# A change to a kernel

A Trainium2 kernel in raw Bass. Each change is traced through the code before it is run; then its result is given, and at the end why.

## The inputs

The reference program's inputs, by name, type and shape:

~~~text
x: float32 [32, 32, 512]
itok_B_0_23: int32 [32]
itok_B_0_2: int32 [32]
L0_cond_W: float32 [512, 512]
L0_cond_b: float32 [512]
L0_cond_lora_As: float32 [32, 512, 16]
L0_cond_lora_Bs: float32 [32, 16, 512]
L0_attn_Wq: float32 [512, 512]
L0_attn_Wk: float32 [512, 128]
L0_attn_Wv: float32 [512, 128]
L0_attn_Wo: float32 [512, 512]
L0_attn_cos: float32 [512, 16]
L0_attn_sin: float32 [512, 16]
L0_cond2_W: float32 [512, 512]
L0_cond2_lora_A: float32 [5, 512, 32]
L0_cond2_lora_B_w: float32 [512, 32]
L0_ffn_router_w: float32 [4, 512]
L0_ffn_A: float32 [4, 16, 512]
L0_ffn_B: float32 [4, 512, 16]
~~~

## The kernel

This version passes the check below. Parts that the changes do not touch are left out, as marked.

~~~python
from contextlib import ExitStack
import numpy as np
import concourse.bass as bass
from concourse import mybir
F32 = mybir.dt.float32
F32R = mybir.dt.float32r
I32 = mybir.dt.int32
ALU = mybir.AluOpType
ACT = mybir.ActivationFunctionType
AX = mybir.AxisListType
P = 128
B, T, D = 32, 32, 512
KT = D // P
G = 4
SEQ = B // G
TOK = SEQ * T
TT = TOK // P
HD, NG, PH = 16, 8, 4
R1, R2 = 16, 32
SLOTS, LABELS = 32, 5
E, R = 4, 16
EW = E * R + E
PAIRS = SEQ // 2
NEG = -3.0e38
ACT_SLOTS = 2
C_ID, C_ROT, C_CAUSAL, C_KG, C_SLOT, C_LABEL, C_VG, C_TRI, C_N = 0, 128, 256, 288, 296, 304, 308, 324, 340
# ... lines 27 to 43 left out
def program(nc, x, slot_ids, label_ids, cW, cb, lA, lB, wq, wk, wv, wo, cos, sin, w2, a2, bw, rw, fA, fB, consts, out):
    ctx = ExitStack()
    with ctx:
        def sb(name, shape, dt=F32):
            return ctx.enter_context(nc.sbuf_tensor(name, shape, dt))
        def sem(name):
            return ctx.enter_context(nc.semaphore(name))
        K = sb("K", [P, C_N])
# ... lines 52 to 54 left out
        WT = [sb(f"WT{i}", [P, KT, D], F32R) for i in "hl"]
# ... lines 56 to 65 left out
        RA = sb("RA", [EW, D])
        RAT = sb("RAT", [P, KT, EW])
        RT = sb("RT", [P, KT, EW])
# ... lines 69 to 71 left out
        BT = sb("BT", [E * R, D])
# ... lines 73 to 75 left out
        CS = sb("CS", [P, 2, T])
# ... lines 77 to 97 left out
        PT = sb("PT", [P, 2, 2, 2, P])
        cT = [sb(f"cT{i}", [P, PH, SEQ, T], F32R) for i in "hl"]
        xres = sb("xres", [P, TT, D])
        x1 = sb("x1", [P, TT, D])
# ... lines 102 to 105 left out
        mid = sb("mid", [P, TT, EW])
        m1 = sb("m1", [P, TT])
        lm = sb("lm", [P, TT, E])
        gt = sb("gt", [P, TT, E, E])
        eq = sb("eq", [P, TT, E, E])
        rk = sb("rk", [P, TT, E])
        le = sb("le", [P, TT, E])
        gw = sb("gw", [P, TT, E])
        gs = sb("gs", [P, TT])
        gr = sb("gr", [P, TT])
        gate = sb("gate", [P, TT, E])
        mg = sb("mg", [P, TT, P])
        mgT = sb("mgT", [E * R, TT, P])
        bank = [ctx.enter_context(nc.psum_tensor(f"bank{i}", [P, 512], F32)) for i in range(8)]
        FR, SMALL, SC, PTB, CTX, OUT = bank[0:2], bank[2], bank[3:5], bank[5], bank[6], bank[7]
        TB = [OUT, PTB]
        d_ids, d_K, d_cs, d_W, d_b, d_q, d_k, d_v, d_o, d_w2, d_bw, d_ra, d_bf = map(
            sem, "d_ids d_K d_cs d_W d_b d_q d_k d_v d_o d_w2 d_bw d_ra d_bf".split())
        d_x, d_slot, d_xres, d_a2, d_out = map(sem, "d_x d_slot d_xres d_a2 d_out".split())
# ... lines 125 to 131 left out
        rotk_ps, rotq_ps, k_sin, q_sin, k_cos, q_cos, k_rope, q_rope, kbd_sb, vr_ps, vbd_sb = map(
            sem, "rotk_ps rotq_ps k_sin q_sin k_cos q_cos k_rope q_rope kbd_sb vr_ps vbd_sb".split())
        sc_ps, masked, maxed, shifted, exped, summed, recip, normed, pt_ps, pt_sb, ctx_ps, ctx_sb = map(
            sem, "sc_ps masked maxed shifted exped summed recip normed pt_ps pt_sb ctx_ps ctx_sb".split())
        wo_ps, x1_sb, x1T_ps, x1T_sb, low_ps, low_sb, mid_ps, mid_sb = map(
            sem, "wo_ps x1_sb x1T_ps x1T_sb low_ps low_sb mid_ps mid_sb".split())
        g_step, g_exp, g_mid, mgT_ps, mgT_sb, dl_ps, fin_sb = map(
            sem, "g_step g_exp g_mid mgT_ps mgT_sb dl_ps fin_sb".split())
        ident = K[:, C_ID:C_ID + P]
        rot = K[:, C_ROT:C_ROT + P]
        xg = x.rearrange("(g t p) s d -> g p t (s d)", g=G, p=4) if False else x
        def load_slots(eng, g, seqs=range(SEQ)):
            for s in seqs:
                slot = eng.value_load(ids[0:1, 0, bass.ds(g * SEQ + s, 1)], min_val=0, max_val=SLOTS - 1)
# ... lines 146 to 151 left out
        def _(sp):
            xf = x.rearrange("(g t s) u d -> g t (s u) d", g=G, t=TT)
            of = out.rearrange("(g t s) u d -> g t (s u) d", g=G, t=TT)
            def load_x(g):
                for t in range(TT):
                    sp.dma_start(xin[:, t, :], xf[bass.ds(g, 1), t].rearrange("a p d -> p (a d)")).then_inc(d_x, 16)
            def load_labels(g):
                for s in range(SEQ):
                    label = sp.value_load(ids[0:1, 1, bass.ds(g * SEQ + s, 1)], min_val=0, max_val=LABELS - 1)
                    sp.dma_start(A2n[:, s].rearrange("p k r -> p (k r)"),
                                 a2[bass.ds(label, 1)].rearrange("a (p k) r -> p (a k r)", k=KT)).then_inc(d_a2, 16)
            def load_xres(g):
                for t in range(TT):
                    sp.dma_start(xres[:, t, :], xf[bass.ds(g, 1), t].rearrange("a p d -> p (a d)")).then_inc(d_xres, 16)
            def front_loads(g):
                sp.wait_ge(xT_ps, 2 * g)
                load_x(g)
                sp.wait_ge(A1_l, g)
                sp.wait_ge(y_ps, 2 * g)
                load_slots(sp, g)
            def back_loads(g):
                sp.wait_ge(x1_sb, TT * g)
                load_xres(g)
                sp.wait_ge(a2_laid, g)
                load_labels(g)
            def store(g):
                sp.wait_ge(fin_sb, TT * (g + 1))
                for t in range(TT):
                    sp.dma_start(of[bass.ds(g, 1), t].rearrange("a p d -> p (a d)"), x1[:, t, :]).then_inc(d_out, 16)
            sp.dma_start(ids[:, 0], slot_ids.rearrange("(a b) -> a b", a=1)).then_inc(d_ids, 16)
            sp.dma_start(ids[:, 1], label_ids.rearrange("(a b) -> a b", a=1)).then_inc(d_ids, 16)
            load_x(0)
            sp.dma_start(bias[:], cb.rearrange("(c p) -> p c", p=P), allow_slow_non_contiguous=True).then_inc(d_b, 16)
            sp.wait_ge(d_ids, 32)
            load_slots(sp, 0, range(ACT_SLOTS, SEQ))
# ... lines 187 to 190 left out
            sp.dma_start(RA[0:E * R], fA.rearrange("e r d -> (e r) d")).then_inc(d_ra, 16)
            sp.dma_start(RA[E * R:EW], rw).then_inc(d_ra, 16)
            sp.wait_ge(WT_l, KT)
            sp.dma_start(W2[:], w2.rearrange("(c p) i -> p c i", p=P)).then_inc(d_w2, 16)
# ... lines 195 to 203 left out
            with sp.Fori(0, G - 2) as g:
                front_loads(g + 2)
                back_loads(g + 1)
                store(g)
            back_loads(G - 1)
            store(G - 2)
            store(G - 1)
            sp.wait_ge(d_out, 16 * TT * G)
        @block.scalar
        def _(act):
            act.dma_start(K[:], consts).then_inc(d_K, 16)
            for c in range(KT):
                act.dma_start(Wn[:, c], cW[P * c:P * (c + 1)]).then_inc(d_W, 16)
            act.dma_start(Wqn[:], wq.rearrange("(c p) n -> p c n", p=P)).then_inc(d_q, 16)
            act.wait_ge(d_ids, 32)
            load_slots(act, 0, range(ACT_SLOTS))
            def copy(dst, src):
                return nc.scalar.copy(dst, src)
            def lay_adapters(g):
                act.wait_ge(d_slot, 16 * 2 * SEQ * (g + 1))
                if not (isinstance(g, int) and g == 0):
                    act.wait_ge(h_ps, g)
                copy(A1[0][:].rearrange("p k s r -> p s k r"), A1n[:]).then_inc(a1_laid, 1)
            def lay_labels(g):
                act.wait_ge(d_a2, 16 * SEQ * (g + 1))
                if not (isinstance(g, int) and g == 0):
                    act.wait_ge(low_ps, TT * g)
                copy(A2[:].rearrange("p k s r -> p s k r"), A2n[:]).then_inc(a2_laid, 1)
            def x_cols(g):
                for h in range(2):
                    act.wait_ge(xT_ps, 2 * g + h + 1)
                    copy(xT[0][:, 2 * h:2 * h + 2].rearrange("p k t -> p (k t)"), FR[h][:]).then_inc(xT_sb, 1)
            def y_cols(g, h):
                act.wait_ge(y_ps, 2 * g + h + 1)
                for c in (2 * h, 2 * h + 1):
                    nc.scalar.activation(yT[:, c, :], FR[h][:, (c % 2) * TOK:(c % 2 + 1) * TOK], ACT.Identity,
                                         bias=bias[:, c:c + 1]).then_inc(y_sb, 1)
            def q_cols(g, h):
                act.wait_ge(q_ps, 2 * g + h + 1)
                copy(qk[:, 2 * h:2 * h + 2].rearrange("p k t -> p (k t)"), FR[h][:]).then_inc(q_sb, 1)
            def kv_cols(g):
                act.wait_ge(kv_ps, g + 1)
                copy(qk[:, PH, :], SMALL[:, 0:TOK]).then_inc(kv_sb, 1)
                copy(v[:].rearrange("p t n -> p (t n)"), SMALL[:, TOK:2 * TOK]).then_inc(kv_sb, 1)
            def exp(g, j):
                act.wait_ge(shifted, PAIRS * g + j + 1)
                nc.scalar.activation(ex[:, j].rearrange("p a b -> p (a b)"), sm[:, j % 2].rearrange("p a b -> p (a b)"),
                                     ACT.Exp, scale=HD ** -0.5).then_inc(exped, 1)
            def pt_copy(g, j):
                act.wait_ge(pt_ps, PAIRS * g + j + 1)
                copy(PT[:, j % 2].rearrange("p a b c -> p (a b c)"), PTB[:]).then_inc(pt_sb, 1)
            def ctx_copy(g, j):
                act.wait_ge(ctx_ps, PAIRS * g + j + 1)
                copy(cT[0][:, :, 2 * j:2 * j + 2, :].rearrange("p h s t -> p s h t"),
                     CTX[:, 0:2 * P].rearrange("p (s h t) -> p s h t", s=2, h=PH)).then_inc(ctx_sb, 1)
            def x1_cols(g, t):
                act.wait_ge(x1T_ps, TT * g + t + 1)
                copy(x1T[:, t].rearrange("p k n -> p (k n)"), TB[t][:]).then_inc(x1T_sb, 1)
            def gate_exp(g):
                act.wait_ge(g_step, 10 * g + 2)
                nc.scalar.activation(le[:].rearrange("p t e -> p (t e)"), lm[:].rearrange("p t e -> p (t e)"),
                                     ACT.Exp).then_inc(g_exp, 1)
            def mgT_copy(g):
                for t in range(TT):
                    act.wait_ge(mgT_ps, TT * g + t + 1)
                    copy(mgT[:, t], TB[t][0:E * R, 0:P]).then_inc(mgT_sb, 1)
            def both(a, b, first=False):
                if a is not None:
                    lay_adapters(a)
                    x_cols(a)
                if first:
                    y_cols(a, 0)
                    exp(b, 0)
                    exp(b, 1)
                else:
                    exp(b, 0)
                    gate_exp(b - 1)
                    if a is not None:
                        y_cols(a, 0)
                    exp(b, 1)
                    mgT_copy(b - 1)
                if a is not None:
                    y_cols(a, 1)
                pt_copy(b, 0)
                ctx_copy(b, 0)
                exp(b, 2)
                lay_labels(b)
                pt_copy(b, 1)
                ctx_copy(b, 1)
                exp(b, 3)
                if a is not None:
                    q_cols(a, 0)
                pt_copy(b, 2)
                ctx_copy(b, 2)
                if a is not None:
                    q_cols(a, 1)
                pt_copy(b, 3)
                ctx_copy(b, 3)
                if a is not None:
                    kv_cols(a)
                x1_cols(b, 0)
                x1_cols(b, 1)
            x_cols(0)
            for k in range(KT):
                act.wait_ge(w_ps, k + 1)
                copy(WT[0][:, k], bank[3 + k][:]).then_inc(WT_h, 1)
            lay_adapters(0)
            act.wait_ge(d_b, 16)
            y_cols(0, 0)
            y_cols(0, 1)
            q_cols(0, 0)
            q_cols(0, 1)
            kv_cols(0)
            act.wait_ge(w_ps, KT + 2)
            copy(RAT[:].rearrange("p c n -> p (c n)"), OUT[:, 0:KT * EW]).then_inc(w_sb, 1)
            act.wait_ge(d_o, 16 * NG)
            for h in range(PH):
                copy(Wo[0][:, h], Won[:, h]).then_inc(Wo_h, 1)
            act.wait_ge(w_ps, KT + 3)
            copy(RT[:].rearrange("p c n -> p (c n)"), PTB[:, 0:KT * EW]).then_inc(w_sb, 1)
            copy(C4[:], PTB[:, KT * EW:(KT + 1) * EW]).then_inc(w_sb, 1)
            act.wait_ge(w_ps, KT + 4)
            nc.scalar.mul(BT[:].rearrange("q (p k) -> q k p", k=KT),
                          CTX[0:E * R].rearrange("q (k p) -> q k p", k=KT), 4.0).then_inc(w_sb, 1)
            both(1, 0, first=True)
            with act.Fori(1, G - 1) as g:
                both(g + 1, g)
            both(None, G - 1)
            gate_exp(G - 1)
            mgT_copy(G - 1)
        @block.gpsimd
        def _(pool):
            def adapters_rest(g):
                pool.wait_ge(a1_laid, g + 1)
                if not (isinstance(g, int) and g == 0):
                    pool.wait_ge(h_ps, g)
                nc.gpsimd.tensor_tensor(A1[1][:].rearrange("p k s r -> p s k r"), A1n[:],
                                        A1[0][:].bitcast(F32).rearrange("p k s r -> p s k r"), ALU.subtract).then_inc(A1_l, 1)
            def norm(g, j):
                pool.wait_ge(recip, PAIRS * g + j + 1)
                nc.gpsimd.tensor_tensor(ex[:, j], ex[:, j],
                                        ri[:, j, :, None].broadcast_to((P, 2 * NG, T)), ALU.mult).then_inc(normed, 1)
            def times_cos(dst, src, n):
                return nc.gpsimd.tensor_tensor(dst, src, CS[:, 0, None, :].broadcast_to((P, n, T)), ALU.mult)
            def q_times_cos(g, h):
                pool.wait_ge(q_sb, 2 * g + h + 1)
                s = slice(2 * h, 2 * h + 2)
                times_cos(qkc[:, s].rearrange("p h (s t) -> p (h s) t", t=T),
                          qk[:, s].rearrange("p h (s t) -> p (h s) t", t=T), 2 * SEQ).then_inc(q_cos, 1)
            def k_times_cos(g):
                pool.wait_ge(kv_sb, 2 * g + 1)
                times_cos(qkc[:, PH].rearrange("p (s t) -> p s t", t=T),
                          qk[:, PH].rearrange("p (s t) -> p s t", t=T), SEQ).then_inc(k_cos, 1)
            def k_sum(g):
                pool.wait_ge(k_sin, g + 1)
                pool.wait_ge(k_cos, g + 1)
                nc.gpsimd.tensor_tensor(kr[:], qkc[:, PH], qks[:, PH], ALU.add).then_inc(k_rope, 1)
            def q_sum(g, h):
                pool.wait_ge(q_sin, 2 * g + h + 1)
                pool.wait_ge(q_cos, 2 * g + h + 1)
                s = slice(2 * h, 2 * h + 2)
                nc.gpsimd.tensor_tensor(qr[:, :, s, :].rearrange("p s h t -> p h s t"),
                                        qkc[:, s].rearrange("p h (s t) -> p h s t", t=T),
                                        qks[:, s].rearrange("p h (s t) -> p h s t", t=T), ALU.add).then_inc(q_rope, 1)
            def k_blocks(g, j):
                if j == 0:
# ... lines 370 to 399 left out
        def _(dve):
            V = nc.vector
            def x_rest(g):
                for h in range(2):
                    dve.wait_ge(xT_sb, 2 * g + h + 1)
                    V.tensor_tensor(xT[1][:, 2 * h:2 * h + 2].rearrange("p k t -> p (k t)"), FR[h][:],
                                    xT[0][:, 2 * h:2 * h + 2].bitcast(F32).rearrange("p k t -> p (k t)"),
                                    ALU.subtract).then_inc(xT_l, 1)
            def y_split(g, h):
                for c in (2 * h, 2 * h + 1):
                    dve.wait_ge(y_sb, KT * g + c + 1)
                    V.tensor_copy(yS[0][:, c], yT[:, c]).then_inc(yT_h, 1)
                    dve.wait_ge(yT_h, KT * g + c + 1)
                    V.tensor_tensor(yS[1][:, c], yT[:, c], yS[0][:, c].bitcast(F32), ALU.subtract).then_inc(yT_l, 1)
            def ctx_rest(g, j):
                dve.wait_ge(ctx_sb, PAIRS * g + j + 1)
                V.tensor_tensor(cT[1][:, :, 2 * j:2 * j + 2, :].rearrange("p h s t -> p s h t"),
                                CTX[:, 0:2 * P].rearrange("p (s h t) -> p s h t", s=2, h=PH),
                                cT[0][:, :, 2 * j:2 * j + 2, :].bitcast(F32).rearrange("p h s t -> p s h t"),
                                ALU.subtract).then_inc(cT_l, 1)
            def adapter_mask(g):
                dve.wait_ge(h_ps, g + 1)
                V.tensor_tensor(hT[:].rearrange("p (s t) -> p s t", t=T), SMALL[:, 0:TOK].rearrange("p (s t) -> p s t", t=T),
                                K[:, C_SLOT:C_SLOT + SEQ, None].broadcast_to((P, SEQ, T)), ALU.mult).then_inc(h_sb, 1)
            def shift(g, j):
                dve.wait_ge(sc_ps, PAIRS * g + j + 1)
                V.tensor_tensor(sm[:, j % 2], SC[j % 2][:].rearrange("p (a s) -> p a s", s=T),
                                K[:, None, C_CAUSAL:C_CAUSAL + T].broadcast_to((P, 2 * NG, T)), ALU.add).then_inc(masked, 1)
                dve.wait_ge(masked, PAIRS * g + j + 1)
                V.tensor_reduce(mx[:, j], sm[:, j % 2], AX.X, ALU.max).then_inc(maxed, 1)
                dve.wait_ge(maxed, PAIRS * g + j + 1)
                V.tensor_tensor(sm[:, j % 2], sm[:, j % 2], mx[:, j, :, None].broadcast_to((P, 2 * NG, T)),
                                ALU.subtract).then_inc(shifted, 1)
            def sums(g, j):
                dve.wait_ge(exped, PAIRS * g + j + 1)
                V.tensor_reduce(su[:, j], ex[:, j], AX.X, ALU.add).then_inc(summed, 1)
                dve.wait_ge(summed, PAIRS * g + j + 1)
                V.reciprocal(ri[:, j], su[:, j]).then_inc(recip, 1)
            def times_sin(dst, src, n):
                return V.tensor_tensor(dst, src, CS[:, 1, None, :].broadcast_to((P, n, T)), ALU.mult)
            def k_times_sin(g):
                dve.wait_ge(rotk_ps, g + 1)
                times_sin(qks[:, PH].rearrange("p (s t) -> p s t", t=T),
                          SMALL[:, 0:TOK].rearrange("p (s t) -> p s t", t=T), SEQ).then_inc(k_sin, 1)
            def q_times_sin(g, h):
                dve.wait_ge(rotq_ps, 2 * g + h + 1)
                times_sin(qks[:, 2 * h:2 * h + 2].rearrange("p h (s t) -> p (h s) t", t=T),
                          FR[h][:].rearrange("p (a t) -> p a t", t=T), 2 * SEQ).then_inc(q_sin, 1)
            def v_blocks(g, t):
                dve.wait_ge(vr_ps, TT * g + t + 1)
                for half in range(2):
                    V.tensor_tensor(Vbd[:, half, 4 * t:4 * t + 4].rearrange("p s (g d) -> p s g d", d=HD),
                                    SMALL[:].rearrange("p (s g d) -> p s g d", s=4, d=HD),
                                    K[:, None, C_VG + NG * half:C_VG + NG * (half + 1), None].broadcast_to((P, 4, NG, HD)),
                                    ALU.mult).then_inc(vbd_sb, 1)
            def residual(g, t):
                dve.wait_ge(wo_ps, TT * g + t + 1)
                dve.wait_ge(d_xres, 16 * (TT * g + TT))
                if not (isinstance(g, int) and g == 0):
                    dve.wait_ge(d_out, 16 * TT * g)
                V.tensor_tensor(x1[:, t], TB[t][:], xres[:, t], ALU.add).then_inc(x1_sb, 1)
            def label_mask(g, t):
                dve.wait_ge(low_ps, TT * g + t + 1)
                V.tensor_tensor(lT[:, t].rearrange("p (s t) -> p s t", t=T), TB[t][:, 0:P].rearrange("p (s t) -> p s t", t=T),
                                K[:, C_LABEL:C_LABEL + 4, None].broadcast_to((P, 4, T)), ALU.mult).then_inc(low_sb, 1)
            def gates(g):
                def step(n, ins):
                    ins.then_inc(g_step, 1)
                    dve.wait_ge(g_step, 10 * g + n)
                for t in range(TT):
                    dve.wait_ge(mid_ps, TT * g + t + 1)
                    V.tensor_copy(mid[:, t], TB[t][:, 0:EW]).then_inc(mid_sb, 1)
                dve.wait_ge(mid_sb, TT * g + TT)
                lg = mid[:, :, E * R:EW]
                of_j, of_e = lg[:, :, None, :].broadcast_to((P, TT, E, E)), lg[:, :, :, None].broadcast_to((P, TT, E, E))
                step(1, V.tensor_reduce(m1[:], lg, AX.X, ALU.max))
                step(2, V.tensor_tensor(lm[:], lg, m1[:, :, None].broadcast_to((P, TT, E)), ALU.subtract))
                step(3, V.tensor_tensor(eq[:], of_j, of_e, ALU.is_equal))
                step(4, V.tensor_tensor(eq[:], eq[:], K[:, None, C_TRI:C_TRI + E * E].rearrange("p a (e j) -> p a e j", e=E)
                                        .broadcast_to((P, TT, E, E)), ALU.mult))
                step(5, V.tensor_tensor(gt[:], of_j, of_e, ALU.is_gt))
                step(6, V.tensor_tensor(gt[:], gt[:], eq[:], ALU.add))
                step(7, V.tensor_reduce(rk[:], gt[:], AX.X, ALU.add))
                dve.wait_ge(g_exp, g + 1)
                step(8, V.scalar_tensor_tensor(out=gw[:], in0=rk[:], scalar=1.5, in1=le[:], op0=ALU.is_lt, op1=ALU.mult))
                step(9, V.tensor_reduce(gs[:], gw[:], AX.X, ALU.add))
                step(10, V.reciprocal(gr[:], gs[:]))
                V.tensor_tensor(gate[:], gw[:], gr[:, :, None].broadcast_to((P, TT, E)), ALU.mult).then_inc(g_mid, 1)
                dve.wait_ge(g_mid, (TT + 1) * g + 1)
                for t in range(TT):
                    V.tensor_tensor(mg[:, t, 0:E * R].rearrange("p (e r) -> p e r", e=E), mid[:, t, 0:E * R].rearrange("p (e r) -> p e r", e=E),
                                    gate[:, t, :, None].broadcast_to((P, E, R)), ALU.mult).then_inc(g_mid, 1)
            def finish(g):
                for n, t in enumerate((1, 0)):
                    dve.wait_ge(dl_ps, TT * g + n + 1)
                    V.tensor_tensor(x1[:, t], TB[t][:], x1[:, t], ALU.add).then_inc(fin_sb, 1)
            def both(a, b, first=False):
                if a is not None:
                    x_rest(a)
                if not first:
                    shift(b, 0)
                if a is not None:
                    adapter_mask(a)
                if first:
                    shift(b, 0)
                else:
                    gates(b - 1)
                shift(b, 1)
                sums(b, 0)
                if a is not None:
                    y_split(a, 0)
                sums(b, 1)
                if not first:
                    finish(b - 1)
                if a is not None:
                    y_split(a, 1)
                shift(b, 2)
                ctx_rest(b, 0)
                sums(b, 2)
                shift(b, 3)
                ctx_rest(b, 1)
                sums(b, 3)
                ctx_rest(b, 2)
                ctx_rest(b, 3)
                if a is not None:
                    k_times_sin(a)
                residual(b, 0)
                if a is not None:
                    q_times_sin(a, 0)
                    q_times_sin(a, 1)
                residual(b, 1)
                if a is not None:
                    v_blocks(a, 0)
                label_mask(b, 0)
                if a is not None:
                    v_blocks(a, 1)
                label_mask(b, 1)
            V.memset(mg[:], 0.0)
            x_rest(0)
            for k in range(KT):
                dve.wait_ge(WT_h, k + 1)
                V.tensor_tensor(WT[1][:, k], bank[3 + k][:], WT[0][:, k].bitcast(F32), ALU.subtract).then_inc(WT_l, 1)
            dve.wait_ge(d_K, 16)
            V.tensor_copy(spread[:], ident.rearrange("p (s t) -> p s t", s=4)[:, :, None, :].broadcast_to((P, 4, 4, T))).then_inc(spread_laid, 1)
            dve.wait_ge(d_q, 16)
            for c in range(KT):
# ... lines 546 to 548 left out
                V.tensor_tensor(Wq[1][:, c].rearrange("p h (g d) -> p h g d", g=NG), wide,
                                Wq[0][:, c].bitcast(F32).rearrange("p h (g d) -> p h g d", g=NG), ALU.subtract).then_inc(wq_laid, 1)
            adapter_mask(0)
            dve.wait_ge(d_cs, 32)
            V.tensor_copy(cs8[:], cs[:, :, None, :].broadcast_to((T, 2, NG, HD))).then_inc(cs_laid, 1)
            y_split(0, 0)
            y_split(0, 1)
# ... lines 556 to 559 left out
            dve.wait_ge(Wk_h, 1)
            V.tensor_tensor(Wk[1][:], Wkn[:], Wk[0][:].bitcast(F32), ALU.subtract).then_inc(Wk_l, 1)
            dve.wait_ge(d_bw, 16)
            V.tensor_copy(Bw4[:], Bw[:, :, None, :].broadcast_to((P, KT, 4, R2))).then_inc(bw_laid, 1)
            dve.wait_ge(d_bf, 16)
            V.tensor_copy(Bk[:], Bf[:].rearrange("p e k r -> p k e r")).then_inc(bf_laid, 1)
            dve.wait_ge(q_sb, 2)
            V.tensor_tensor(qkc[:, 2:4].rearrange("p h (s t) -> p (h s) t", t=T), qk[:, 2:4].rearrange("p h (s t) -> p (h s) t", t=T),
                            CS[:, 0, None, :].broadcast_to((P, 2 * SEQ, T)), ALU.mult).then_inc(q_cos, 1)
            k_times_sin(0)
            q_times_sin(0, 0)
# ... lines 571 to 573 left out
            for h in range(PH):
                dve.wait_ge(Wo_h, h + 1)
                V.tensor_tensor(Wo[1][:, h], Won[:, h], Wo[0][:, h].bitcast(F32), ALU.subtract).then_inc(Wo_l, 1)
            both(1, 0, first=True)
            with dve.Fori(1, G - 1) as g:
                both(g + 1, g)
            both(None, G - 1)
            gates(G - 1)
            finish(G - 1)
        @block.tensor
        def _(pe):
            def mm(dst, lhsT, rhs, start, stop):
                return nc.tensor.matmul(dst, lhsT, rhs, start=start, stop=stop)
            def mm3(dst, lhsT, rhs, start, stop):
                mm(dst, lhsT[0], rhs[0], start, False)
                mm(dst, lhsT[0], rhs[1], False, False)
                return mm(dst, lhsT[1], rhs[0], False, stop)
            def tr(dst, src, n=P):
                return nc.tensor.transpose(dst, src, ident[0:n, 0:n])
            def x_transposes(g):
                pe.wait_ge(d_x, 16 * (TT * g + TT))
                for h in range(2):
                    for k in (2 * h, 2 * h + 1):
                        for t in range(TT):
                            c = (k % 2) * TOK + t * P
                            i = tr(FR[h][:, c:c + P], xin[:, t, k:D:KT])
                    i.then_inc(xT_ps, 1)
            def adapter_in(g):
                pe.wait_ge(xT_l, 2 * g + 2)
                pe.wait_ge(A1_l, g + 1)
                for k in range(KT):
                    i = mm3(SMALL[:, 0:TOK], [w[:, k].rearrange("p s r -> p (s r)") for w in A1],
                            [z[:, k] for z in xT], k == 0, k == KT - 1)
                i.then_inc(h_ps, 1)
            def y_base(g, h):
                for c in (2 * h, 2 * h + 1):
                    dst = FR[h][:, (c % 2) * TOK:(c % 2 + 1) * TOK]
                    for k in range(KT):
                        w, z = [w[:, k, P * c:P * (c + 1)] for w in WT], [z[:, k] for z in xT]
                        for n, (u, r) in enumerate(((0, 0), (0, 1), (1, 0))):
                            if isinstance(g, int) and g == 0 and c == 0 and n == 0:
                                pe.wait_ge(WT_l, k + 1)
                            nc.tensor.matmul(dst, w[u], z[r], start=(c % 2 == 0 and k == 0 and n == 0), stop=False,
                                             skip_group_check=True)
            def y_adapter(g, h):
                if h == 0:
                    pe.wait_ge(h_sb, g + 1)
                for c in (2 * h, 2 * h + 1):
                    dst = FR[h][:, (c % 2) * TOK:(c % 2 + 1) * TOK]
                    i = nc.tensor.matmul(dst, B1[:, P * c:P * (c + 1)], hT[:], start=False, stop=True, skip_group_check=True)
                i.then_inc(y_ps, 1)
            def y_tiles(g, h):
                y_base(g, h)
                y_adapter(g, h)
            def q_tiles(g, h):
                if h == 0:
                    pe.wait_ge(yT_l, KT * (g + 1))
                for q in (2 * h, 2 * h + 1):
                    dst = FR[h][:, (q % 2) * TOK:(q % 2 + 1) * TOK]
                    for c in range(KT):
                        i = mm3(dst, [w[:, c, q] for w in Wq], [z[:, c] for z in yS], c == 0, c == KT - 1)
                i.then_inc(q_ps, 1)
            def kv_tiles(g):
                for c in range(KT):
                    mm3(SMALL[:, 0:TOK], [w[:, c] for w in Wk], [z[:, c] for z in yS], c == 0, c == KT - 1)
                for t in range(TT):
                    for c in range(KT):
                        i = mm(SMALL[:, TOK + P * t:TOK + P * (t + 1)], yT[:, c, P * t:P * (t + 1)], Wv[:, c],
                               c == 0, c == KT - 1)
                i.then_inc(kv_ps, 1)
            def rotate_k(g):
                pe.wait_ge(kv_sb, 2 * g + 2)
                mm(SMALL[:, 0:TOK], rot, qk[:, PH], True, True).then_inc(rotk_ps, 1)
            def rotate_q(g):
                for h in range(2):
                    pe.wait_ge(q_sb, 2 * g + h + 1)
                    mm(FR[h][:], rot, qk[:, 2 * h:2 * h + 2].rearrange("p h t -> p (h t)"), True, True).then_inc(rotq_ps, 1)
            def v_spread(g, t):
                if t == 0:
                    pe.wait_ge(k_sin, g + 1)
                else:
                    pe.wait_ge(vbd_sb, 2 * TT * g + 2)
                for s in range(4):
                    i = mm(SMALL[:, P * s:P * (s + 1)],
                           spread[:, s].rearrange("p a t -> p (a t)"), v[:, t], True, True)
                i.then_inc(vr_ps, 1)
            def scores(g, j):
                if j < 2:
                    pe.wait_ge(q_rope, 2 * g + 2)
                    if not (isinstance(g, int) and g == 0):
                        pe.wait_ge(masked, PAIRS * g - 2 + j + 1)
                else:
                    pe.wait_ge(masked, PAIRS * g + j - 1)
                pe.wait_ge(kbd_sb, PAIRS * g + j + 1)
                for s in range(2):
                    i = mm(SC[j % 2][:, 2 * P * s:2 * P * (s + 1)], qr[:, 2 * j + s].rearrange("p h t -> p (h t)"),
                           Kbd[:, 2 * j + s].rearrange("p g t -> p (g t)"), True, True)
                i.then_inc(sc_ps, 1)
            def p_transposes(g, j):
                pe.wait_ge(normed, PAIRS * g + j + 1)
                if j > 0:
                    pe.wait_ge(pt_sb, PAIRS * g + j)
                for s in range(2):
                    for half in range(2):
                        c = (2 * s + half) * P
                        i = tr(PTB[:, c:c + P], ex[:, j].rearrange("p a t -> p (a t)")[:, c:c + P])
                i.then_inc(pt_ps, 1)
            def context(g, j):
                pe.wait_ge(pt_sb, PAIRS * g + j + 1)
                if j == 0:
                    pe.wait_ge(vbd_sb, 2 * TT * (g + 1))
                else:
                    pe.wait_ge(cT_l, PAIRS * g + j)
                for s in range(2):
                    for half in range(2):
                        i = mm(CTX[:, P * s:P * (s + 1)], Vbd[:, half, 2 * j + s], PT[:, j % 2, s, half], half == 0, half == 1)
                i.then_inc(ctx_ps, 1)
            def project(g, t):
                pe.wait_ge(cT_l, PAIRS * g + 2 * (t + 1))
                if isinstance(g, int) and g == 0 and t == 0:
                    pe.wait_ge(Wo_l, PH)
                for h in range(PH):
                    i = mm3(TB[t][:], [c[:, h, 4 * t:4 * t + 4].rearrange("p s t -> p (s t)") for c in cT],
                            [w[:, h] for w in Wo], h == 0, h == PH - 1)
                i.then_inc(wo_ps, 1)
            def x1_transposes(g, t):
                pe.wait_ge(x1_sb, TT * g + t + 1)
                for k in range(KT):
                    i = tr(TB[t][:, P * k:P * (k + 1)], x1[:, t, k:D:KT])
                i.then_inc(x1T_ps, 1)
            def label_in(g, t):
                pe.wait_ge(x1T_sb, TT * g + t + 1)
                pe.wait_ge(a2_laid, g + 1)
                for k in range(KT):
                    i = mm(TB[t][:, 0:P], A2[:, k, 4 * t:4 * t + 4].rearrange("p s r -> p (s r)"), x1T[:, t, k], k == 0, k == KT - 1)
                i.then_inc(low_ps, 1)
            def mid_logits(g, t):
                pe.wait_ge(low_sb, TT * g + t + 1)
                for k in range(KT):
                    mm(TB[t][:, 0:EW], x1T[:, t, k], RT[:, k], k == 0, False)
                mm(TB[t][:, 0:EW], lT[:, t], C4[:], False, True).then_inc(mid_ps, 1)
            def mid_transposes(g):
                for t in range(TT):
                    pe.wait_ge(g_mid, (TT + 1) * g + t + 2)
                    tr(TB[t][:, 0:P], mg[:, t]).then_inc(mgT_ps, 1)
            def deltas(g):
                pe.wait_ge(mgT_sb, TT * (g + 1))
                for t in (1, 0):
                    mm(TB[t][:], mgT[:, t], BT[:], True, True).then_inc(dl_ps, 1)
            def both(a, b, first=False):
                if a is not None:
                    x_transposes(a)
                if not first:
                    scores(b, 0)
                    scores(b, 1)
                if a is not None:
                    adapter_in(a)
                    y_tiles(a, 0)
                if first:
                    scores(b, 0)
                    scores(b, 1)
                if a is not None:
                    y_base(a, 1)
                if not first:
                    mid_transposes(b - 1)
                if a is not None:
                    y_adapter(a, 1)
                if not first:
                    deltas(b - 1)
                scores(b, 2)
                if not first:
                    pe.wait_ge(fin_sb, TT * (b - 1) + 1)
                p_transposes(b, 0)
                context(b, 0)
                scores(b, 3)
                p_transposes(b, 1)
                context(b, 1)
                if a is not None:
                    q_tiles(a, 0)
                p_transposes(b, 2)
                context(b, 2)
                if a is not None:
                    q_tiles(a, 1)
                p_transposes(b, 3)
                if a is not None:
                    kv_tiles(a)
                context(b, 3)
                if a is not None:
                    rotate_k(a)
                if not first:
                    pe.wait_ge(fin_sb, TT * b)
                project(b, 0)
                if a is not None:
                    rotate_q(a)
                project(b, 1)
                x1_transposes(b, 0)
                if a is not None:
                    v_spread(a, 0)
                x1_transposes(b, 1)
                label_in(b, 0)
                if a is not None:
                    v_spread(a, 1)
                label_in(b, 1)
                mid_logits(b, 0)
                mid_logits(b, 1)
            pe.wait_ge(d_K, 16)
            x_transposes(0)
            pe.wait_ge(d_W, 16 * KT)
# ... lines 782 to 821 left out
                i = tr(CTX[0:E * R, P * c:P * (c + 1)], Bk[:, c].rearrange("p e r -> p (e r)"))
            i.then_inc(w_ps, 1)
            pe.wait_ge(w_sb, 5)
            both(1, 0, first=True)
            with pe.Fori(1, G - 1) as g:
                both(g + 1, g)
            both(None, G - 1)
            mid_transposes(G - 1)
            deltas(G - 1)
_INS = ["x", "itok_B_0_23", "itok_B_0_2", "L0_cond_W", "L0_cond_b", "L0_cond_lora_As", "L0_cond_lora_Bs",
        "L0_attn_Wq", "L0_attn_Wk", "L0_attn_Wv", "L0_attn_Wo", "L0_attn_cos", "L0_attn_sin",
        "L0_cond2_W", "L0_cond2_lora_A", "L0_cond2_lora_B_w", "L0_ffn_router_w", "L0_ffn_A", "L0_ffn_B"]
def kernel(**inputs):
    import concourse.bacc as bacc
    from concourse.bass_utils import run_bass_kernel_spmd
    nc = bacc.Bacc("TRN2", target_bir_lowering=False, num_devices=1)
    arrays, args = {}, []
    for name in _INS:
        a = np.ascontiguousarray(inputs[name])
        arrays[name] = a
        args.append(nc.dram_tensor(name, a.shape, mybir.dt.from_np(a.dtype), kind="ExternalInput").ap())
    arrays["constants"] = shape_constants()
    args.append(nc.dram_tensor("constants", (P, C_N), F32, kind="ExternalInput").ap())
    args.append(nc.dram_tensor("out", (B, T, D), F32, kind="ExternalOutput").ap())
# ... lines 846 to 849 left out
~~~

## The check

Each version is built for the chip and then run in the instruction-level simulator with its race detector on. The run must end, and the outputs must be finite and agree with the reference within bounds. A version can fail by a data race, a semaphore race, a deadlock, NaN or inf, wrong values, a read of memory that it has not written, or a refusal by the build. The simulator fills memory that was never written with NaN and refuses most reads of bytes that still belong to an earlier tile.

## Change 1, to the kernel above

~~~diff
--- before.py
+++ after.py
@@ -135,8 +135,8 @@
             sem, "sc_ps masked maxed shifted exped summed recip normed pt_ps pt_sb ctx_ps ctx_sb".split())
         wo_ps, x1_sb, x1T_ps, x1T_sb, low_ps, low_sb, mid_ps, mid_sb = map(
             sem, "wo_ps x1_sb x1T_ps x1T_sb low_ps low_sb mid_ps mid_sb".split())
-        g_step, g_exp, g_mid, mgT_ps, mgT_sb, dl_ps, fin_sb = map(
-            sem, "g_step g_exp g_mid mgT_ps mgT_sb dl_ps fin_sb".split())
+        g_step, g_exp, gated, g_mid, mgT_ps, mgT_sb, dl_ps, fin_sb = map(
+            sem, "g_step g_exp gated g_mid mgT_ps mgT_sb dl_ps fin_sb".split())
         ident = K[:, C_ID:C_ID + P]
         rot = K[:, C_ROT:C_ROT + P]
         xg = x.rearrange("(g t p) s d -> g p t (s d)", g=G, p=4) if False else x
@@ -207,7 +207,9 @@
                 store(g)
             back_loads(G - 1)
             store(G - 2)
-            store(G - 1)
+            for t in range(TT):
+                sp.wait_ge(fin_sb, TT * (G - 1) + t + 1)
+                sp.dma_start(of[G - 1, t], x1[:, t, :]).then_inc(d_out, 16)
             sp.wait_ge(d_out, 16 * TT * G)
         @block.scalar
         def _(act):
@@ -259,18 +261,18 @@
             def x1_cols(g, t):
                 act.wait_ge(x1T_ps, TT * g + t + 1)
                 copy(x1T[:, t].rearrange("p k n -> p (k n)"), TB[t][:]).then_inc(x1T_sb, 1)
-            def gate_exp(g):
-                act.wait_ge(g_step, 10 * g + 2)
-                nc.scalar.activation(le[:].rearrange("p t e -> p (t e)"), lm[:].rearrange("p t e -> p (t e)"),
+            def gate_exp(g, t=None):
+                n, ts = (0, slice(0, TT)) if t is None else (t, slice(t, t + 1))
+                act.wait_ge(g_step, 10 * (g + n) + 2)
+                nc.scalar.activation(le[:, ts].rearrange("p t e -> p (t e)"), lm[:, ts].rearrange("p t e -> p (t e)"),
                                      ACT.Exp).then_inc(g_exp, 1)
-            def mgT_copy(g):
-                for t in range(TT):
+            def mgT_copy(g, t=None):
+                for t in range(TT) if t is None else (t,):
                     act.wait_ge(mgT_ps, TT * g + t + 1)
                     copy(mgT[:, t], TB[t][0:E * R, 0:P]).then_inc(mgT_sb, 1)
             def both(a, b, first=False):
-                if a is not None:
-                    lay_adapters(a)
-                    x_cols(a)
+                lay_adapters(a)
+                x_cols(a)
                 if first:
                     y_cols(a, 0)
                     exp(b, 0)
@@ -278,29 +280,24 @@
                 else:
                     exp(b, 0)
                     gate_exp(b - 1)
-                    if a is not None:
-                        y_cols(a, 0)
+                    y_cols(a, 0)
                     exp(b, 1)
                     mgT_copy(b - 1)
-                if a is not None:
-                    y_cols(a, 1)
+                y_cols(a, 1)
                 pt_copy(b, 0)
                 ctx_copy(b, 0)
+                pt_copy(b, 1)
                 exp(b, 2)
-                lay_labels(b)
-                pt_copy(b, 1)
+                q_cols(a, 0)
                 ctx_copy(b, 1)
                 exp(b, 3)
-                if a is not None:
-                    q_cols(a, 0)
                 pt_copy(b, 2)
+                lay_labels(b)
+                q_cols(a, 1)
                 ctx_copy(b, 2)
-                if a is not None:
-                    q_cols(a, 1)
                 pt_copy(b, 3)
+                kv_cols(a)
                 ctx_copy(b, 3)
-                if a is not None:
-                    kv_cols(a)
                 x1_cols(b, 0)
                 x1_cols(b, 1)
             x_cols(0)
@@ -328,9 +325,28 @@
             both(1, 0, first=True)
             with act.Fori(1, G - 1) as g:
                 both(g + 1, g)
-            both(None, G - 1)
-            gate_exp(G - 1)
-            mgT_copy(G - 1)
+            b = G - 1
+            exp(b, 0)
+            gate_exp(b - 1)
+            exp(b, 1)
+            mgT_copy(b - 1)
+            exp(b, 2)
+            pt_copy(b, 0)
+            ctx_copy(b, 0)
+            pt_copy(b, 1)
+            exp(b, 3)
+            lay_labels(b)
+            ctx_copy(b, 1)
+            pt_copy(b, 2)
+            x1_cols(b, 0)
+            ctx_copy(b, 2)
+            pt_copy(b, 3)
+            ctx_copy(b, 3)
+            gate_exp(b, 0)
+            mgT_copy(b, 0)
+            x1_cols(b, 1)
+            gate_exp(b, 1)
+            mgT_copy(b, 1)
         @block.gpsimd
         def _(pool):
             def adapters_rest(g):
@@ -462,57 +478,55 @@
                 dve.wait_ge(low_ps, TT * g + t + 1)
                 V.tensor_tensor(lT[:, t].rearrange("p (s t) -> p s t", t=T), TB[t][:, 0:P].rearrange("p (s t) -> p s t", t=T),
                                 K[:, C_LABEL:C_LABEL + 4, None].broadcast_to((P, 4, T)), ALU.mult).then_inc(low_sb, 1)
-            def gates(g):
-                def step(n, ins):
+            def gates(g, one=None):
+                tiles = range(TT) if one is None else (one,)
+                n, ts, nt = (0, slice(0, TT), TT) if one is None else (one, slice(one, one + 1), 1)
+                def step(i, ins):
                     ins.then_inc(g_step, 1)
-                    dve.wait_ge(g_step, 10 * g + n)
-                for t in range(TT):
+                    dve.wait_ge(g_step, 10 * (g + n) + i)
+                for t in tiles:
                     dve.wait_ge(mid_ps, TT * g + t + 1)
                     V.tensor_copy(mid[:, t], TB[t][:, 0:EW]).then_inc(mid_sb, 1)
-                dve.wait_ge(mid_sb, TT * g + TT)
-                lg = mid[:, :, E * R:EW]
-                of_j, of_e = lg[:, :, None, :].broadcast_to((P, TT, E, E)), lg[:, :, :, None].broadcast_to((P, TT, E, E))
-                step(1, V.tensor_reduce(m1[:], lg, AX.X, ALU.max))
-                step(2, V.tensor_tensor(lm[:], lg, m1[:, :, None].broadcast_to((P, TT, E)), ALU.subtract))
-                step(3, V.tensor_tensor(eq[:], of_j, of_e, ALU.is_equal))
-                step(4, V.tensor_tensor(eq[:], eq[:], K[:, None, C_TRI:C_TRI + E * E].rearrange("p a (e j) -> p a e j", e=E)
-                                        .broadcast_to((P, TT, E, E)), ALU.mult))
-                step(5, V.tensor_tensor(gt[:], of_j, of_e, ALU.is_gt))
-                step(6, V.tensor_tensor(gt[:], gt[:], eq[:], ALU.add))
-                step(7, V.tensor_reduce(rk[:], gt[:], AX.X, ALU.add))
-                dve.wait_ge(g_exp, g + 1)
-                step(8, V.scalar_tensor_tensor(out=gw[:], in0=rk[:], scalar=1.5, in1=le[:], op0=ALU.is_lt, op1=ALU.mult))
-                step(9, V.tensor_reduce(gs[:], gw[:], AX.X, ALU.add))
-                step(10, V.reciprocal(gr[:], gs[:]))
-                V.tensor_tensor(gate[:], gw[:], gr[:, :, None].broadcast_to((P, TT, E)), ALU.mult).then_inc(g_mid, 1)
-                dve.wait_ge(g_mid, (TT + 1) * g + 1)
-                for t in range(TT):
+                dve.wait_ge(mid_sb, TT * g + tiles[-1] + 1)
+                lg = mid[:, ts, E * R:EW]
+                of_j, of_e = lg[:, :, None, :].broadcast_to((P, nt, E, E)), lg[:, :, :, None].broadcast_to((P, nt, E, E))
+                step(1, V.tensor_reduce(m1[:, ts], lg, AX.X, ALU.max))
+                step(2, V.tensor_tensor(lm[:, ts], lg, m1[:, ts, None].broadcast_to((P, nt, E)), ALU.subtract))
+                step(3, V.tensor_tensor(eq[:, ts], of_j, of_e, ALU.is_equal))
+                step(4, V.tensor_tensor(eq[:, ts], eq[:, ts], K[:, None, C_TRI:C_TRI + E * E].rearrange("p a (e j) -> p a e j", e=E)
+                                        .broadcast_to((P, nt, E, E)), ALU.mult))
+                step(5, V.tensor_tensor(gt[:, ts], of_j, of_e, ALU.is_gt))
+                step(6, V.tensor_tensor(gt[:, ts], gt[:, ts], eq[:, ts], ALU.add))
+                step(7, V.tensor_reduce(rk[:, ts], gt[:, ts], AX.X, ALU.add))
+                dve.wait_ge(g_exp, g + n + 1)
+                step(8, V.scalar_tensor_tensor(out=gw[:, ts], in0=rk[:, ts], scalar=1.5, in1=le[:, ts], op0=ALU.is_lt, op1=ALU.mult))
+                step(9, V.tensor_reduce(gs[:, ts], gw[:, ts], AX.X, ALU.add))
+                step(10, V.reciprocal(gr[:, ts], gs[:, ts]))
+                V.tensor_tensor(gate[:, ts], gw[:, ts], gr[:, ts, None].broadcast_to((P, nt, E)), ALU.mult).then_inc(gated, 1)
+                dve.wait_ge(gated, g + n + 1)
+                for t in tiles:
                     V.tensor_tensor(mg[:, t, 0:E * R].rearrange("p (e r) -> p e r", e=E), mid[:, t, 0:E * R].rearrange("p (e r) -> p e r", e=E),
                                     gate[:, t, :, None].broadcast_to((P, E, R)), ALU.mult).then_inc(g_mid, 1)
-            def finish(g):
-                for n, t in enumerate((1, 0)):
+            def finish(g, order=(1, 0)):
+                for n, t in enumerate(order):
                     dve.wait_ge(dl_ps, TT * g + n + 1)
                     V.tensor_tensor(x1[:, t], TB[t][:], x1[:, t], ALU.add).then_inc(fin_sb, 1)
             def both(a, b, first=False):
-                if a is not None:
-                    x_rest(a)
+                x_rest(a)
                 if not first:
                     shift(b, 0)
-                if a is not None:
-                    adapter_mask(a)
+                adapter_mask(a)
                 if first:
                     shift(b, 0)
                 else:
                     gates(b - 1)
                 shift(b, 1)
                 sums(b, 0)
-                if a is not None:
-                    y_split(a, 0)
+                y_split(a, 0)
                 sums(b, 1)
                 if not first:
                     finish(b - 1)
-                if a is not None:
-                    y_split(a, 1)
+                y_split(a, 1)
                 shift(b, 2)
                 ctx_rest(b, 0)
                 sums(b, 2)
@@ -521,18 +535,14 @@
                 sums(b, 3)
                 ctx_rest(b, 2)
                 ctx_rest(b, 3)
-                if a is not None:
-                    k_times_sin(a)
+                k_times_sin(a)
                 residual(b, 0)
-                if a is not None:
-                    q_times_sin(a, 0)
-                    q_times_sin(a, 1)
+                q_times_sin(a, 0)
+                q_times_sin(a, 1)
                 residual(b, 1)
-                if a is not None:
-                    v_blocks(a, 0)
+                v_blocks(a, 0)
                 label_mask(b, 0)
-                if a is not None:
-                    v_blocks(a, 1)
+                v_blocks(a, 1)
                 label_mask(b, 1)
             V.memset(mg[:], 0.0)
             x_rest(0)
@@ -577,9 +587,28 @@
             both(1, 0, first=True)
             with dve.Fori(1, G - 1) as g:
                 both(g + 1, g)
-            both(None, G - 1)
-            gates(G - 1)
-            finish(G - 1)
+            b = G - 1
+            shift(b, 0)
+            gates(b - 1)
+            shift(b, 1)
+            sums(b, 0)
+            finish(b - 1)
+            sums(b, 1)
+            shift(b, 2)
+            shift(b, 3)
+            ctx_rest(b, 0)
+            sums(b, 2)
+            ctx_rest(b, 1)
+            sums(b, 3)
+            residual(b, 0)
+            ctx_rest(b, 2)
+            ctx_rest(b, 3)
+            label_mask(b, 0)
+            gates(b, 0)
+            residual(b, 1)
+            label_mask(b, 1)
+            gates(b, 1)
+            finish(b, (0, 1))
         @block.tensor
         def _(pe):
             def mm(dst, lhsT, rhs, start, stop):
@@ -712,67 +741,56 @@
                 for k in range(KT):
                     mm(TB[t][:, 0:EW], x1T[:, t, k], RT[:, k], k == 0, False)
                 mm(TB[t][:, 0:EW], lT[:, t], C4[:], False, True).then_inc(mid_ps, 1)
-            def mid_transposes(g):
-                for t in range(TT):
-                    pe.wait_ge(g_mid, (TT + 1) * g + t + 2)
-                    tr(TB[t][:, 0:P], mg[:, t]).then_inc(mgT_ps, 1)
-            def deltas(g):
-                pe.wait_ge(mgT_sb, TT * (g + 1))
-                for t in (1, 0):
-                    mm(TB[t][:], mgT[:, t], BT[:], True, True).then_inc(dl_ps, 1)
+            def mid_transpose(g, t):
+                pe.wait_ge(g_mid, TT * g + t + 1)
+                tr(TB[t][:, 0:P], mg[:, t]).then_inc(mgT_ps, 1)
+            def delta(g, t, copied=TT):
+                pe.wait_ge(mgT_sb, TT * g + copied)
+                mm(TB[t][:], mgT[:, t], BT[:], True, True).then_inc(dl_ps, 1)
             def both(a, b, first=False):
-                if a is not None:
-                    x_transposes(a)
+                x_transposes(a)
                 if not first:
                     scores(b, 0)
                     scores(b, 1)
-                if a is not None:
-                    adapter_in(a)
-                    y_tiles(a, 0)
+                adapter_in(a)
+                y_tiles(a, 0)
                 if first:
                     scores(b, 0)
                     scores(b, 1)
-                if a is not None:
-                    y_base(a, 1)
+                y_base(a, 1)
                 if not first:
-                    mid_transposes(b - 1)
-                if a is not None:
-                    y_adapter(a, 1)
+                    mid_transpose(b - 1, 0)
+                    mid_transpose(b - 1, 1)
+                y_adapter(a, 1)
                 if not first:
-                    deltas(b - 1)
+                    delta(b - 1, 1)
+                    delta(b - 1, 0)
                 scores(b, 2)
                 if not first:
                     pe.wait_ge(fin_sb, TT * (b - 1) + 1)
                 p_transposes(b, 0)
+                scores(b, 3)
                 context(b, 0)
-                scores(b, 3)
                 p_transposes(b, 1)
+                q_tiles(a, 0)
                 context(b, 1)
-                if a is not None:
-                    q_tiles(a, 0)
                 p_transposes(b, 2)
+                q_tiles(a, 1)
                 context(b, 2)
-                if a is not None:
-                    q_tiles(a, 1)
                 p_transposes(b, 3)
-                if a is not None:
-                    kv_tiles(a)
+                kv_tiles(a)
                 context(b, 3)
-                if a is not None:
-                    rotate_k(a)
+                rotate_k(a)
                 if not first:
                     pe.wait_ge(fin_sb, TT * b)
                 project(b, 0)
-                if a is not None:
-                    rotate_q(a)
+                rotate_q(a)
                 project(b, 1)
                 x1_transposes(b, 0)
-                if a is not None:
-                    v_spread(a, 0)
+                v_spread(a, 0)
                 x1_transposes(b, 1)
                 label_in(b, 0)
-                if a is not None:
-                    v_spread(a, 1)
+                v_spread(a, 1)
                 label_in(b, 1)
                 mid_logits(b, 0)
                 mid_logits(b, 1)
@@ -825,9 +843,36 @@
             both(1, 0, first=True)
             with pe.Fori(1, G - 1) as g:
                 both(g + 1, g)
-            both(None, G - 1)
-            mid_transposes(G - 1)
-            deltas(G - 1)
+            b = G - 1
+            scores(b, 0)
+            scores(b, 1)
+            mid_transpose(b - 1, 0)
+            mid_transpose(b - 1, 1)
+            scores(b, 2)
+            delta(b - 1, 1)
+            delta(b - 1, 0)
+            scores(b, 3)
+            pe.wait_ge(fin_sb, TT * b)
+            p_transposes(b, 0)
+            context(b, 0)
+            p_transposes(b, 1)
+            context(b, 1)
+            p_transposes(b, 2)
+            project(b, 0)
+            context(b, 2)
+            p_transposes(b, 3)
+            x1_transposes(b, 0)
+            context(b, 3)
+            label_in(b, 0)
+            mid_logits(b, 0)
+            project(b, 1)
+            mid_transpose(b, 0)
+            x1_transposes(b, 1)
+            delta(b, 0, 1)
+            label_in(b, 1)
+            mid_logits(b, 1)
+            mid_transpose(b, 1)
+            delta(b, 1)
 _INS = ["x", "itok_B_0_23", "itok_B_0_2", "L0_cond_W", "L0_cond_b", "L0_cond_lora_As", "L0_cond_lora_Bs",
         "L0_attn_Wq", "L0_attn_Wk", "L0_attn_Wv", "L0_attn_Wo", "L0_attn_cos", "L0_attn_sin",
         "L0_cond2_W", "L0_cond2_lora_A", "L0_cond2_lora_B_w", "L0_ffn_router_w", "L0_ffn_A", "L0_ffn_B"]
~~~

### Trace

1. The hunks in order.
 - Semaphores: `gated` is added.
 - SP: the last store splits per tile, waiting `fin_sb` 7 and 8.
 - ACT helpers: `gate_exp` and `mgT_copy` take an optional tile.
 - ACT `both`: `pt_copy(b,1)`, `q_cols`, `lay_labels` and `kv_cols` move. The last group gets its own sequence.
 - DVE: `gates` works on slices of `m1 lm eq gt rk le gw gs gr gate`. `g_mid` loses the gate increment. `finish` takes an order. A tail sequence is written out.
 - PE: `mid_transpose` and `delta` work per tile. `both` moves `scores(b,3)` and `q_tiles`. The tail touches OUT, PTB, CTX and SC.

2. Does every `g_mid` wait match its increments? The `gate` product now increments `gated`, so `g_mid` rises by two a group. `pe.wait_ge(g_mid, TT * g + t + 1)` is 1, 2 for g=0 and 3, 4 for g=1. For g=3 it is 7, 8, and tile 0 is written first. `dve.wait_ge(gated, g + n + 1)` gives 1, 2, 3, then 4 and 5. The counts agree.

3. `g_step` reaches 30 after groups 0 to 2. In the tail `gates(3,0)` waits 31..40 and `gates(3,1)` waits 41..50. `gate_exp(3,0)` waits 32 and `gate_exp(3,1)` waits 42, which are the two `lm` writes. `g_exp` is awaited at 4, then 5. ACT writes `le[:, 0:1]` before DVE step 8 reads the same slice, and likewise for tile 1. With nt=1, `lg` is [128,1,4], the compare outputs are [128,1,4,4] and `m1[:, ts]` is [128,1]. All are fp32 in SBUF, so the operands stay legal for VectorE and ScalarE.

4. Does the reordered `both` overwrite `PT`? `pt_copy(b,1)` writes slot 1, `pt_copy(b,2)` slot 0. The latter follows `ctx_copy(b,0)` on ACT, which waited for `ctx_ps` 4b+1, so context 0 has finished reading slot 0. `pt_copy(b,3)` likewise comes after `ctx_copy(b,1)`. The slots are safe.

5. Can the steady loop block? With b=1, a=2:
 - PE `scores(1,3)` waits `masked` 6, set by `shift(1,1)`, which precedes any context work. `context(1,0)` waits `pt_sb` 5.
 - `p_transposes(1,1)` needs `normed` 6, from `sums(1,1)` before `finish(0)`. ACT's `pt_copy(1,1)` therefore does not depend on `exp(1,2)`.
 - `exp(1,2)` needs `shift(1,2)`, which comes before `ctx_rest(1,0)` on DVE.
 - `q_tiles(2,0)` needs `yT_l` 12, from `y_split(2,1)`, also earlier. ACT then runs `q_cols(2,0)` before `ctx_copy(1,1)`, the PE's order.
 - `context(1,2)` needs `cT_l` 6 and `pt_sb` 7. ACT does `exp 3`, `pt_copy 2`, `lay_labels`, `q_cols(2,1)`, and PE has issued `q_tiles(2,1)` first.
 - `kv_tiles` comes before `context(1,3)`, and `kv_cols` before `ctx_copy(1,3)`.
 No cycle appears.

6. `lay_labels(b)` waits for `d_a2` 128(b+1). SP's `back_loads(b)` depends on `x1_sb` 2b and `a2_laid` b, both from the previous group. The preceding `store` waits on earlier `finish` calls only. It does not depend on work behind ACT's wait.

7. Do early `q_cols(a,0)` or `kv_cols(a)` overwrite live data? `qk` of group b was consumed before `q_rope` 2b+2 and `kbd_sb`, both awaited by group b's scores, which precede these tiles on PE. `v` of group b was read by `v_spread(b)` earlier on PE. FR halves were drained by `y_cols`, since `q_tiles` waits `yT_l`. SMALL was consumed by `adapter_mask`, which `y_adapter` awaited through `h_sb`. These close.

8. `scores(b,3)` overwrites SC[1] after `masked` 4b+2, so DVE has read it. In the tail, `shift(3,2)` and `shift(3,3)` run together. They reuse `sm` slots 0 and 1, and `sums(3,1)` has waited `exped` 14, so exps 0 and 1 have read both. `exp(3,2)` before `pt_copy(3,0)` needs `finish(2)`, which needs deltas, which need `mgT_copy(2)`, placed earlier on ACT.

9. Tail, middle part:
 - `project(3,0)` waits `cT_l` 14, from `ctx_rest(3,1)`. OUT was last read by `finish(2)`, covered by `fin_sb` 6.
 - `residual(3,0)` waits `d_out` 96. SP's `store(2)` needs `fin_sb` 6, already done.
 - `context(3,2)` and `p_transposes(3,3)` need `sums(3,3)` and `pt_copy(3,2)`, both before DVE's `residual(3,0)` and ACT's `x1_cols(3,0)`.
 - `x1_transposes(3,0)` then lets ACT go on to `ctx_copy(3,2)`, DVE to `ctx_rest(3,2)`, and PE to `context(3,3)`.
 `cT` seqs 4..7 are written only after contexts 2 and 3, which follow project 0 in PE order. The Trainium skill's TensorE page says matmuls complete in program order, so even interleaved head strides are ordered.

10. Does `project(3,1)` hit PTB while it is being copied? It waits `cT_l` 16, which requires context 3, hence `pt_sb` 16, the end of `pt_copy(3,3)`. DVE is then in `gates(3,0)` on OUT, a different bank. The PSUM page's bank × quadrant collision rule is met: `mid_transpose(3,0)` waits `g_mid` 7 after `mid[:,0]` was copied.

11. Tail end: `mgT_copy(3,0)` raises `mgT_sb` to 7, and `delta(3,0,1)` waits exactly 7. ACT's next `x1_cols(3,1)` follows `x1_transposes(3,1)`, fed by `residual(3,1)` after `gates(3,0)`. Then low, mask, `mid_logits(3,1)`, `gates(3,1)`, exp, `g_mid` 8, `mgT_sb` 8, `delta(3,1)`. `dl_ps` 7 is tile 0 and 8 is tile 1, matching `finish(b, (0, 1))`.

12. SP waits 7 for x1[:,0] and 8 for x1[:,1], matching that order. `of[G - 1, t]` is [128,512], as is `x1[:, t, :]`. Total `d_out` is 8 × 16 = 128. `residual(3,1)` waits 96, already met and before either final store can start.

13. Could `finish(2)` in order (1,0) meet swapped deltas? Tail and loop call `delta(b-1,1)` then `delta(b-1,0)`. The first transpose into PTB waits `fin_sb` 6 in the tail and 2(b-1)+1 in the loop, where tile 1 finishes first. It is ordered.

14. The Pool sequence around `k_blocks` is left out. The earlier `scores(b,3)` would hang only if its `kbd_sb` sat behind a context-dependent Pool operation such as `norm(b,2)`. The printed lines show no such order.

15. Every printed count and buffer reuse closes, and no cycle was found. The riskiest new access is `project(3,1)` into PTB amid the last pair, closed by `pe.wait_ge(cT_l, PAIRS * g + 2 * (t + 1))` at 16. The residual risk is a hang through the hidden Pool order. The forecast is a pass.

Verdict before the run: it passes the check (chance of passing: 88 in 100).

### Result

The version passed the check.

## Why change 1 passed

A near version deadlocked:

~~~text
DeadlockException: Deadlock detected!
simulate(): machine quiescent with 38 timeline(s) still parked — deadlock:
  core 0 I-1180: parked on SemWait { wait: SyncWait { sync_type: semaphore, id: 170, ant_name: Some("ctx_ps"), wait_mode: sem_ge_imm, wait_value: Some(16), wait_reg: None }, receive_overhead_ns: 8 }
  core 0 I-1750: parked on SemWait { wait: SyncWait { sync_type: semaphore, id: 176, ant_name: Some("low_ps"), wait_mode: sem_ge_imm, wait_value: Some(7), wait_reg: None }, receive_overhead_ns: 7 }
[cut]
~~~

From that version to this one:

~~~diff
--- before.py
+++ after.py
@@ -602,7 +602,7 @@
             sums(b, 3)
             residual(b, 0)
-            label_mask(b, 0)
             ctx_rest(b, 2)
             ctx_rest(b, 3)
+            label_mask(b, 0)
             gates(b, 0)
             residual(b, 1)
~~~

The easiest place to break is the hand-written last group on VectorE. There, two products that PE waits for share one queue with a mask that waits for PE.

For b=3, `context(b, 3)` executes `pe.wait_ge(cT_l, PAIRS * g + j)`, which is 15. The fifteenth increment comes from `ctx_rest(b, 2)`. PE reaches `label_in(b, 0)` only after `context(b, 3)`, and only that call raises `low_ps` to 7, the value `label_mask(b, 0)` awaits. So `ctx_rest(b, 2)` must stand before `label_mask(b, 0)` on VectorE, and this version has it there.

The near version put `label_mask(b, 0)` first. VectorE parked on `low_ps` 7 (likely I-1750), PE could not pass `cT_l` 15, and ACT's `ctx_copy(b, 3)` parked on `ctx_ps` 16 (likely I-1180). The message prints the two awaited values. The PE link comes from the code, since the message is cut.

The rule comes from the code: an engine's queue must not hold a wait ahead of the increment on which that wait depends. The simulator pass settles nothing about the chip (a chip run: not run).

The trace in hindsight. The forecast was right. Step 9 decided it: after `x1_transposes(3,0)` it sends ACT to `ctx_copy(3,2)`, "DVE to `ctx_rest(3,2)`", and PE to `context(3,3)`. It did not write out `cT_l` 15 or `low_ps` 7, nor test `label_mask(3,0)` against them. Step 15 put the chief risk at `project(3,1)` instead. Step 14 rested on left-out Pool lines, and the passing run settles that doubt for the simulator: no hang from the Pool order.

To carry over. When a loop body is rewritten by hand as a tail with two pipelines interleaved, check for each wait on an engine's queue that the chain of increments leading to it does not need an instruction placed later on that same queue. Here the chain is `low_ps` 7, `context(b, 3)`, `cT_l` 15, `ctx_rest(b, 2)`.
